# Level-0 step of the block inverse: whole-head matmuls, one full-bank PSUM layout, and the P0 scratch moved into the decay buffer

A Trainium2 kernel in raw Bass, reviewed for correctness before it was run.

## The reference

~~~python
import numpy as np
import jax
import jax.numpy as jnp
def _softmax(x, axis=-1):
    return jax.nn.softmax(x, axis=axis)
def _gelu(x):
    return jax.nn.gelu(x, approximate=True)
def _silu(x):
    return jax.nn.silu(x)
def _sigmoid(x):
    return jax.nn.sigmoid(x)
def _layernorm(x, axis=-1, eps=1e-05):
    m = jnp.mean(x, axis=axis, keepdims=True)
    v = jnp.var(x, axis=axis, keepdims=True)
    return (x - m) / jnp.sqrt(v + eps)
def _scatter_add(tgt, idx, src, axis=0):
    return tgt.at[idx].add(src)
def _segment_sum(src, seg, n):
    return jax.ops.segment_sum(src, seg, n)
kernel_name = 'mk_prb_d1_jaxref_r8_8d8976'
def setup_inputs(seed: int=0):
    np.random.seed(seed)
    _w = jnp.asarray
    def _L0_attn_setup():
        import jax, jax.numpy as jnp
        import numpy as np
        B, T, DM, H, DH = (4, 256, 128, 16, 64)
        DI = H * DH
        CLIP = 1.0
        LN_EPS = 1e-05
        key = jax.random.key(seed)
        ks = jax.random.split(key, 9)
        def xav(k, shape):
            lim = float(np.sqrt(6.0 / (shape[0] + shape[1])))
            return jax.random.uniform(k, shape, jnp.float32, -lim, lim)
        def kai(k, shape):
            lim = float(1.0 / np.sqrt(shape[1]))
            return jax.random.uniform(k, shape, jnp.float32, -lim, lim)
        return {'x': jax.random.normal(ks[0], (B, T, DM), jnp.float32), 'Wq': xav(ks[1], (DI, DM)), 'Wk': xav(ks[2], (DI, DM)), 'Wv': xav(ks[3], (DI, DM)), 'Wa': kai(ks[4], (DI, DM)), 'ba': jnp.full((DI,), 3.0, jnp.float32), 'Wb': kai(ks[5], (H, DM)), 'bb': jnp.zeros((H,), jnp.float32), 'Wg': kai(ks[6], (H, DM)), 'bg': jnp.zeros((H,), jnp.float32), 'WaR': kai(ks[7], (DI, DM)), 'baR': jnp.full((DI,), 3.0, jnp.float32), 'Wo': xav(ks[8], (DM, DI)), 'ln_w': jnp.ones((DM,), jnp.float32), 'ln_b': jnp.zeros((DM,), jnp.float32)}
    _L0_attn_in = _L0_attn_setup()
    def _L0_ffn_setup():
        import jax, jax.numpy as jnp
        import numpy as np
        D_IN, D_HID = (128, 512)
        def _ternary(key, shape):
            return jax.random.randint(key, shape, -1, 2).astype(jnp.float32)
        def _tlin(x, w, s):
            return jnp.einsum('bsi,oi->bso', x, w) * s
        key = jax.random.key(seed)
        ks = jax.random.split(key, 12)
        inv = lambda fan: 1.0 / np.sqrt(fan).astype(np.float32)
        return {'x': jax.random.normal(ks[0], (4, 256, D_IN), dtype=jnp.float32), 'w1_w': _ternary(ks[1], (D_HID, D_IN)), 'w1_s': jax.random.uniform(ks[2], (D_HID,), dtype=jnp.float32) * inv(D_IN), 'w2_w': _ternary(ks[3], (D_HID, D_IN)), 'w2_s': jax.random.uniform(ks[4], (D_HID,), dtype=jnp.float32) * inv(D_IN), 'h1_w': _ternary(ks[5], (D_HID, D_HID)), 'h1_s': jax.random.uniform(ks[6], (D_HID,), dtype=jnp.float32) * inv(D_HID), 'h2_w': _ternary(ks[7], (D_HID, D_HID)), 'h2_s': jax.random.uniform(ks[8], (D_HID,), dtype=jnp.float32) * inv(D_HID), 'w3_w': _ternary(ks[9], (D_IN, D_HID)), 'w3_s': jax.random.uniform(ks[10], (D_IN,), dtype=jnp.float32) * inv(D_HID)}
    _L0_ffn_in = _L0_ffn_setup()
    _d = {'L0_attn_x': _L0_attn_in['x'], 'L0_attn_Wq': _L0_attn_in['Wq'], 'L0_attn_Wk': _L0_attn_in['Wk'], 'L0_attn_Wv': _L0_attn_in['Wv'], 'L0_attn_Wa': _L0_attn_in['Wa'], 'L0_attn_ba': _L0_attn_in['ba'], 'L0_attn_Wb': _L0_attn_in['Wb'], 'L0_attn_bb': _L0_attn_in['bb'], 'L0_attn_Wg': _L0_attn_in['Wg'], 'L0_attn_bg': _L0_attn_in['bg'], 'L0_attn_WaR': _L0_attn_in['WaR'], 'L0_attn_baR': _L0_attn_in['baR'], 'L0_attn_Wo': _L0_attn_in['Wo'], 'L0_attn_ln_w': _L0_attn_in['ln_w'], 'L0_attn_ln_b': _L0_attn_in['ln_b'], 'L0_ffn_w1_w': _L0_ffn_in['w1_w'], 'L0_ffn_w1_s': _L0_ffn_in['w1_s'], 'L0_ffn_w2_w': _L0_ffn_in['w2_w'], 'L0_ffn_w2_s': _L0_ffn_in['w2_s'], 'L0_ffn_h1_w': _L0_ffn_in['h1_w'], 'L0_ffn_h1_s': _L0_ffn_in['h1_s'], 'L0_ffn_h2_w': _L0_ffn_in['h2_w'], 'L0_ffn_h2_s': _L0_ffn_in['h2_s'], 'L0_ffn_w3_w': _L0_ffn_in['w3_w'], 'L0_ffn_w3_s': _L0_ffn_in['w3_s']}
    _x0 = _d['L0_attn_x']
    _d['L0_attn_x'] = jax.random.normal(jax.random.fold_in(jax.random.key(seed), 1), (16, 256, 128), dtype=_x0.dtype)
    del _x0
    return _d
def reference(L0_attn_x, L0_attn_Wq, L0_attn_Wk, L0_attn_Wv, L0_attn_Wa, L0_attn_ba, L0_attn_Wb, L0_attn_bb, L0_attn_Wg, L0_attn_bg, L0_attn_WaR, L0_attn_baR, L0_attn_Wo, L0_attn_ln_w, L0_attn_ln_b, L0_ffn_w1_w, L0_ffn_w1_s, L0_ffn_w2_w, L0_ffn_w2_s, L0_ffn_h1_w, L0_ffn_h1_s, L0_ffn_h2_w, L0_ffn_h2_s, L0_ffn_w3_w, L0_ffn_w3_s):
    def _L0_attn_ref(x, Wq, Wk, Wv, Wa, ba, Wb, bb, Wg, bg, WaR, baR, Wo, ln_w, ln_b):
        import jax, jax.numpy as jnp
        import numpy as np
        B, T, DM, H, DH = (4, 256, 128, 16, 64)
        DI = H * DH
        CLIP = 1.0
        LN_EPS = 1e-05
        Bs, Ts, _ = x.shape
        residual = x
        mu = jnp.mean(x, -1, keepdims=True)
        var = jnp.mean((x - mu) ** 2, -1, keepdims=True)
        xn = (x - mu) / jnp.sqrt(var + LN_EPS) * ln_w + ln_b
        q = (xn @ Wq.T).reshape(Bs, Ts, H, DH)
        k = (xn @ Wk.T).reshape(Bs, Ts, H, DH)
        v = (xn @ Wv.T).reshape(Bs, Ts, H, DH)
        alpha = jax.nn.sigmoid(xn @ Wa.T + ba).reshape(Bs, Ts, H, DH)
        aR = jax.nn.sigmoid(xn @ WaR.T + baR).reshape(Bs, Ts, H, DH)
        beta = jax.nn.sigmoid(xn @ Wb.T + bb)
        gamma = jax.nn.sigmoid(xn @ Wg.T + bg)
        tm = lambda a: jnp.moveaxis(a, 1, 0)
        xs = (tm(q), tm(k), tm(v), tm(alpha), tm(aR), tm(beta), tm(gamma))
        S0 = jnp.zeros((Bs, H, DH, DH), x.dtype)
        def step(carry, inp):
            S, R = carry
            q_t, k_t, v_t, a_t, aR_t, b_t, g_t = inp
            kn = k_t / jnp.maximum(jnp.linalg.norm(k_t, axis=-1, keepdims=True), 1e-12)
            pred = jnp.einsum('bhji,bhj->bhi', S, kn)
            r = jnp.clip(v_t - pred, -CLIP, CLIP)
            S = a_t[..., None] * S
            kp = jnp.einsum('bhd,bhde->bhe', kn, S)
            S = S + b_t[..., None, None] * kn[..., None] * (v_t - kp)[..., None, :]
            o = jnp.einsum('bhji,bhj->bhi', S, q_t)
            R = aR_t[..., None] * R
            kpR = jnp.einsum('bhd,bhde->bhe', kn, R)
            R = R + g_t[..., None, None] * kn[..., None] * (r - kpR)[..., None, :]
            o = o + jnp.einsum('bhji,bhj->bhi', R, q_t)
            return ((S, R), o)
        _, os = jax.lax.scan(step, (S0, S0), xs)
        out = jnp.moveaxis(os, 0, 1).reshape(Bs, Ts, DI) @ Wo.T
        return out + residual
    def _L0_ffn_ref(x, w1_w, w1_s, w2_w, w2_s, h1_w, h1_s, h2_w, h2_s, w3_w, w3_s):
        import jax, jax.numpy as jnp
        import numpy as np
        D_IN, D_HID = (128, 512)
        def _ternary(key, shape):
            return jax.random.randint(key, shape, -1, 2).astype(jnp.float32)
        def _tlin(x, w, s):
            return jnp.einsum('bsi,oi->bso', x, w) * s
        h = jax.nn.silu(_tlin(x, w1_w, w1_s)) * _tlin(x, w2_w, w2_s)
        h = jax.nn.gelu(_tlin(h, h1_w, h1_s), approximate=False)
        h = jax.nn.gelu(_tlin(h, h2_w, h2_s), approximate=False)
        return _tlin(h, w3_w, w3_s)
    x = L0_attn_x
    xn = _layernorm(x, axis=-1)
    x = x + _L0_attn_ref(xn, L0_attn_Wq, L0_attn_Wk, L0_attn_Wv, L0_attn_Wa, L0_attn_ba, L0_attn_Wb, L0_attn_bb, L0_attn_Wg, L0_attn_bg, L0_attn_WaR, L0_attn_baR, L0_attn_Wo, L0_attn_ln_w, L0_attn_ln_b) + _L0_ffn_ref(xn, L0_ffn_w1_w, L0_ffn_w1_s, L0_ffn_w2_w, L0_ffn_w2_s, L0_ffn_h1_w, L0_ffn_h1_s, L0_ffn_h2_w, L0_ffn_h2_s, L0_ffn_w3_w, L0_ffn_w3_s)
    return x
_drawn_inputs = setup_inputs
def setup_inputs(seed=0):
    import zlib
    import numpy as np
    out = dict(_drawn_inputs(seed))
    spreads = {'L0_attn_ba': (3.0, 0.2),
     'L0_attn_bb': (0.0, 0.1),
     'L0_attn_bg': (0.0, 0.1),
     'L0_attn_baR': (3.0, 0.2),
     'L0_attn_ln_w': (1.0, 0.2),
     'L0_attn_ln_b': (0.0, 0.1)}
    factors = {}
    for name, (base, spread) in spreads.items():
        noise = np.random.default_rng([zlib.crc32(name.encode()), seed]).standard_normal(out[name].shape)
        drawn = base * np.exp(spread * noise) if base else spread * noise
        out[name] = jnp.asarray(drawn.astype(out[name].dtype))
    for name, factor in factors.items():
        out[name] = (out[name] * factor).astype(out[name].dtype)
    return out
~~~

## The kernel before

This version passed the check below.

Parts that the change does not touch are left out, as marked.

~~~python
import math
from contextlib import ExitStack
import numpy as np
import concourse.bass as bass
from concourse import mybir
F32 = mybir.dt.float32
I32 = mybir.dt.int32
ALU = mybir.AluOpType
ACT = mybir.ActivationFunctionType
AX = mybir.AxisListType
P = 128
B, T, DM = 16, 256, 128
H, DH = 16, 64
DI = H * DH
HID = 512
NBLK = B * T // P
QD = H // 4
NQ = B * QD
LAST = NQ - 1
C = 64
NCH = T // C
SUB = 32
MID = SUB // 2 - 1
BASE = 16
NM = 2 * NCH * 2
RING = 4
EPS = 1e-5
NORM_MIN2 = 1e-24
NORM_SHIFT = 20
EXP_MAX = 180.0
FFN_TOK = 512
GROUPS = B * T // FFN_TOK
LANE_STEPS = 2 * (BASE - 1) + 1
OPS = 6
LANE_W = BASE * SUB
LANE_RUN = LANE_W - BASE
WCOLS = 5 * 256
KF_S, QF_S, KP_S, KF_R, QF_R = range(5)
M_ID, M_BD, M_TRI, M_Z0, M_Z1 = 0, 128, 256, 448, 480
NCONST = 512
SEMAPHORES = {
# ... lines 42 to 89 left out
def delta_rule_layer(nc, x, win, woT, wbg_in, bbg_in, nb_in, lnw, lnb,
                     w1T, w2T, h1T, h2T, w3T, s1, s2, sh1, sh2, s3, consts, out):
    ctx = ExitStack()
    with ctx:
        def sb(name, cols, dt=F32, rows=P):
            return ctx.enter_context(nc.sbuf_tensor(name, [rows, cols], dt))
        bank = [ctx.enter_context(nc.psum_tensor(f"bank{i}", [P, 512], F32)) for i in range(8)]
        s = {name: ctx.enter_context(nc.semaphore(name)) for name in SEMAPHORES}
# ... lines 98 to 103 left out
        acc = sb("acc", B * T)
        betas = sb("betas", NM * NQ)
        wbg = sb("wbg", 2 * H)
        ident = cst[:, M_ID:M_ID + P]
        def v3(ap, a):
            return ap.rearrange("p (a c) -> p a c", a=a)
        def v4(ap, a, b):
            return ap.rearrange("p (a b c) -> p a b c", a=a, b=b)
        block = ctx.enter_context(nc.Block())
        with ExitStack() as pa:
            def sa(name, cols):
                return pa.enter_context(nc.sbuf_tensor(name, [P, cols], F32))
            bsum = sa("bsum", 16 * NQ)
            xnT = sa("xnT", B * T)
            xa = sa("xa", B * T)
# ... lines 119 to 132 left out
        with ExitStack() as pb:
            def sbb(name, cols, rows=P):
                return pb.enter_context(nc.sbuf_tensor(name, [rows, cols], F32))
            def ring(name, n, cols):
                return [sbb(f"{name}{i}", cols) for i in range(n)]
            wt = sbb("wt", WCOLS)
            wo = sbb("wo", 2 * DM)
            rst = sbb("rst", 2 * T)
            q = sbb("q", 2 * T)
            n2 = sbb("n2", 2 * T)
            kn = sbb("kn", 2 * T)
            ksq = kn
            ea = sbb("ea", 4 * T)
            ea1 = sbb("ea1", 2 * (T - C))
            dk = sbb("dk", 4 * T + 2 * T + NM)
            cum = sbb("cum", 4 * T)
            erel = sbb("erel", 4 * T)
            ek = sbb("ek", 4 * T + 2 * T + NM)
            efull = sbb("efull", 4 * (T - C))
            Kt = sbb("Kt", NM * 96)
            kend = sbb("kend", 4 * (T - C))
            kq = sbb("kq", 5 * 2 * T)
            KQF = ring("KQF", RING, 5 * 2 * (T - C))
            dec = ring("dec", RING, NM)
            vt = ring("vt", RING, 2 * T)
            kendT = ring("kendT", 3, 4 * (T - C))
            AS = ring("AS", 3, NCH * 2 * 3 * C)
            AR = ring("AR", 3, NCH * 2 * 2 * C)
            lane_n = sbb("lane_n", LANE_W)
            lane_x = sbb("lane_x", LANE_W)
            lane_t = sbb("lane_t", 64)
            lane_id = sbb("lane_id", BASE * BASE)
            XF = sbb("XF", NM * C)
            Zf = ring("Zf", 2, NM * C)
            P0 = sbb("P0", NM * BASE)
            Xc = sbb("Xc", NM * SUB)
            P1 = Xc
            Sst = ring("Sst", 2, P)
            Rst = ring("Rst", 2, P)
            wS = ring("wS", 2, P)
            yS = ring("yS", 2, P)
            wR = ring("wR", 2, P)
            yR = ring("yR", 2, P)
            rS = ring("rS", 2, P)
            rT = sbb("rT", P)
            oS = sbb("oS", 2 * T)
        n_dram = nc.dram_tensor("n_dram", (2, 4, NM, SUB, SUB), F32).ap()
        x_dram = nc.dram_tensor("x_dram", (2, 4, NM, SUB, SUB), F32).ap()
        PA0, PA1, PR0, PR1, IV, SB, RB, OB = bank
        hd = [slice(h * DH, (h + 1) * DH) for h in range(2)]
        def kqf(n, kind, p, c):
            o = (kind * 2 + p) * (T - C) + (c - 1) * C
            return KQF[n % RING][:, o:o + C]
        def prod(n, y, c, p, kind):
            o = ((c * 2 + p) * (3 - y) + kind) * C
            return (AS, AR)[y][n % 3][:, o:o + C]
        def zf(n, y, c, p):
            m = y * 2 * NCH + c * 2 + p
            return Zf[n % 2][:, m * C:(m + 1) * C]
        def pc(t, p):
            return t[:, p * DH:(p + 1) * DH]
        def on(n):
# ... lines 195 to 199 left out
        def _(sp):
# ... lines 201 to 205 left out
            for h in range(2):
                sp.dma_start(bbg[hd[h], :], bbg_in[h].partition_broadcast(DH)).then_inc(s["ld_small"], 16)
            sp.dma_start(nba[:, :], nb_in).then_inc(s["ld_small"], 16)
            sp.dma_start(w1[:, :], w1T).then_inc(s["ld_ffn"], 16)
# ... lines 210 to 216 left out
            sp.wait_ge(s["ready"], 2)
            sp.dma_start(x_dram.rearrange("r e m a b -> (r e m) (a b)"), XF[:, :]).then_inc(s["x_zeroed"], 16)
            def load_weights(n):
                need(sp, "v_ps", n)
# ... lines 221 to 241 left out
            def blocks_out(n, y):
# ... lines 243 to 245 left out
                for e in range(4):
                    quad, cols = slice(e * SUB, (e + 1) * SUB), slice(e % 2 * SUB, (e % 2 + 1) * SUB)
                    src = (AS, AR)[y][n % 3][quad, :].rearrange("p (m k t) -> p m k t", m=2 * NCH, t=C)[:, :, 0, cols]
                    sp.dma_start(n_dram[n % 2, e, y * 2 * NCH:(y + 1) * 2 * NCH].rearrange("m s t -> s m t"), src).then_inc(s["n_out"], 16)
            def lanes_in(n):
                need(sp, "n_out", (n + 1) * 8 * 16)
# ... lines 252 to 279 left out
        def _(pe):
# ... lines 281 to 299 left out
            with pe.Fori(0, GROUPS) as gi:
                for o in range(4):
                    if o >= 2:
                        pe.wait_ge(s["h1_sb"], gi * 4 + (o - 1))
                    pe.matmul(bank[2 * (o % 2)][:, :], w1[:, o * P:(o + 1) * P], xnT[:, bass.ds(gi * FFN_TOK, FFN_TOK)], start=True, stop=True)
                    pe.matmul(bank[2 * (o % 2) + 1][:, :], w2[:, o * P:(o + 1) * P], xnT[:, bass.ds(gi * FFN_TOK, FFN_TOK)], start=True, stop=True).then_inc(s["up_ps"], 1)
                for o in range(4):
                    if o == 0:
# ... lines 308 to 334 left out
            def project_kq(n):
# ... lines 336 to 342 left out
                for p in range(2):
                    ins = pe.matmul(PA1[:, p * T:(p + 1) * T], wcol(0, p), xh(n), start=True, stop=True)
                ins.then_inc(s["q_ps"], 1)
            def project_a(n):
                need(pe, "q_sb", n + 1)
                for p in range(2):
                    ins = pe.matmul(PA1[:, p * T:(p + 1) * T], wcol(2, p), xh(n), start=True, stop=True)
                ins.then_inc(s["a_ps"], 1)
            def norms(n):
                need(pe, "k_sq", n + 1)
                need(pe, "er_sb", n + 1)
                pe.matmul(PA1[:, :], cst[:, M_BD:M_BD + P], ksq[:, :], start=True, stop=True).then_inc(s["n2_ps"], 1)
            def project_r(n):
                need(pe, "ea_sb", n + 1)
                for p in range(2):
                    ins = pe.matmul(PA1[:, p * T:(p + 1) * T], wcol(3, p), xh(n), start=True, stop=True)
                ins.then_inc(s["r_ps"], 1)
            def project_v(n):
                need(pe, "n2_cl", n + 1)
                for c in range(NCH):
                    for h in range(2):
                        ins = pe.matmul(PA1[hd[h], c * P:(c + 1) * P], xh(n)[:, c * C:(c + 1) * C], wt[:, 4 * 256 + h * P:4 * 256 + (h + 1) * P],
                                        start=True, stop=True)
                ins.then_inc(s["v_ps"], 1)
            def turn_kend(n):
                need(pe, "kend", n + 1)
                need(pe, "kn", min(n + 2, NQ))
                need(pe, "vt_sb", min(n + 2, NQ))
                for y in range(2):
                    for m in range(6):
                        for h in range(2):
                            ins = pe.matmul((PA0, PA1)[y][hd[h], m * DH:(m + 1) * DH], kend[hd[h], (y * 6 + m) * C:(y * 6 + m + 1) * C],
                                            ident[hd[h], hd[h]], start=True, stop=True)
                    ins.then_inc(s["kT_ps"], 1)
            def products(n, g):
                y, chunks = (0, (g,)) if g < NCH else (1, (2 * (g - NCH), 2 * (g - NCH) + 1))
                kinds, kq_first = (3, 0) if y == 0 else (2, 3)
                dst = (PR0, PR1)[g % 2]
                need(pe, "kq", n + 1)
                need(pe, "kdiag", n + 1)
                need(pe, "kfar", n + 1)
                need(pe, "pr_sb", OPS * n + g - 1)
                for ci, c in enumerate(chunks):
                    for p in range(2):
                        m = (y * 2 + p) * NCH + c
                        o = (ci * 2 + p) * kinds * C
                        for i in range(2):
                            for h in range(2):
                                rhs = v3(kq[hd[h], :], 5)[:, kq_first:kq_first + kinds, p * T + c * C + i * SUB:p * T + c * C + (i + 1) * SUB]
                                ins = pe.matmul(v3(dst[hd[h], o:o + kinds * C], kinds)[:, :, i * SUB:(i + 1) * SUB],
                                                Kt[hd[h], m * 96 + i * SUB:m * 96 + i * SUB + C], rhs, start=True, stop=True)
                ins.then_inc(s["pr_ps"], 1)
            def level0_nx(n):
                need(pe, "x_in", (n + 1) * 4 * 16)
                need(pe, "n_sb", 2 * n + 2)
                need(pe, "z1", n)
                need(pe, "acc_add", n - 1)
                for y in range(2):
                    for c in range(NCH):
                        for p in range(2):
                            m = y * 2 * NCH + c * 2 + p
                            for e in range(4):
                                r = slice(e * SUB, (e + 1) * SUB)
                                ins = pe.matmul(IV[r, m * BASE:(m + 1) * BASE], prod(n, y, c, p, 0)[r, e % 2 * SUB:(e % 2 + 1) * SUB],
                                                XF[r, m * C + e % 2 * SUB:m * C + e % 2 * SUB + BASE], start=True, stop=True)
                ins.then_inc(s["nx0"], 1)
            def level0_zd(n):
                need(pe, "p0_sb", n + 1)
                need(pe, "zt", n + 1)
                for m in range(NM):
                    for e in range(4):
                        r = slice(e * SUB, (e + 1) * SUB)
                        o = m * C + e % 2 * SUB + BASE
                        ins = pe.matmul(IV[e * SUB:e * SUB + BASE, 256 + m * BASE:256 + (m + 1) * BASE], P0[r, m * BASE:(m + 1) * BASE],
                                        Zf[n % 2][r, o:o + BASE], start=True, stop=True)
                ins.then_inc(s["zd0"], 1)
            def level1_nx(n):
                need(pe, "xc", n + 1)
                for y in range(2):
                    for c in range(NCH):
                        for p in range(2):
                            m = y * 2 * NCH + c * 2 + p
                            for h in range(2):
                                r, t = slice(h * C, h * C + SUB), slice(h * C + SUB, (h + 1) * C)
                                ins = pe.matmul(IV[t, m * SUB:(m + 1) * SUB], prod(n, y, c, p, 0)[r, SUB:C], Xc[r, m * SUB:(m + 1) * SUB],
                                                start=True, stop=True)
                ins.then_inc(s["nx1"], 1)
            def level1_zd(n):
                need(pe, "p1_sb", n + 1)
                for m in range(NM):
                    for h in range(2):
                        r, t = slice(h * C, h * C + SUB), slice(h * C + SUB, (h + 1) * C)
                        ins = pe.matmul(IV[r, m * SUB:(m + 1) * SUB], P1[t, m * SUB:(m + 1) * SUB], Zf[n % 2][t, m * C + SUB:(m + 1) * C],
                                        start=True, stop=True)
                ins.then_inc(s["zd1"], 1)
            def s_w(n, c):
                need(pe, "ss_sb", 3 * n + c)
                need(pe, "sr_sub", 4 * n + c)
                need(pe, "kfull", n + 1)
                for p in range(2):
                    for h in range(2):
                        ins = pe.matmul(pc(SB, p)[hd[h], :], kqf(n, KF_S, p, c)[hd[h], :], pc(Sst[c % 2], p)[hd[h], :], start=True, stop=True)
                ins.then_inc(s["sw_ps"], 1)
            def s_y(n, c):
# ... lines 447 to 454 left out
                for p in range(2):
                    for h in range(2):
                        ins = pe.matmul(SB[hd[h], P + p * DH:P + (p + 1) * DH], zf(n, 0, c, p)[hd[h], :], pc(w, p)[hd[h], :], start=True, stop=True)
                ins.then_inc(s["sy_ps"], 1)
            def s_s(n, c):
                need(pe, "sy_sb", 4 * n + c + 1)
                need(pe, "kT_sb", 2 * n + 2)
                for p in range(2):
                    for h in range(2):
                        o = (p * 3 + c) * C
                        ins = pe.matmul(SB[hd[h], 2 * P + p * DH:2 * P + (p + 1) * DH], kendT[n % 3][hd[h], o:o + C], pc(yS[c % 2], p)[hd[h], :],
                                        start=True, stop=True)
                ins.then_inc(s["ss_ps"], 1)
            def s_o(n, c):
# ... lines 469 to 471 left out
                for p in range(2):
                    for h in range(2):
                        o = OB[hd[h], c * P + p * C:c * P + (p + 1) * C]
                        pe.matmul(o, pc(yS[c % 2], p)[hd[h], :], prod(n, 0, c, p, 1)[hd[h], :], start=(c == 0 and p == 0), stop=False, skip_group_check=True)
                    if c:
                        for h in range(2):
                            o = OB[hd[h], c * P + p * C:c * P + (p + 1) * C]
                            pe.matmul(o, pc(Sst[c % 2], p)[hd[h], :], kqf(n, QF_S, p, c)[hd[h], :], start=False, stop=False, skip_group_check=True)
            def s_p(n, c):
# ... lines 481 to 626 left out
        def _(dve):
# ... lines 628 to 641 left out
            for i, (src, cen, dst) in enumerate(((xa, xc, xc), (xc, sq, sq))):
                link(dve.tensor_reduce(mean, n3(src), axis=AX.X, op=ALU.add))
                link(dve.tensor_scalar(mean, mean, 1.0 / DM, None, ALU.mult))
                dve.tensor_tensor(n3(cen), n3(src), bc(mean), ALU.subtract).then_inc(s["x_ready"], 1)
                dve.wait_ge(s["x_ready"], i + 1)
                dve.wait_ge(s["xc_sq"], i + 1)
# ... lines 648 to 658 left out
            for n in range(2):
                dve.tensor_tensor(v3(bsum[:, n * 512:(n + 1) * 512], 32), v3(bank[n][:, :], 32),
                                  bbg[:, :].unsqueeze(1).to_broadcast([P, 32, 4 * QD]), ALU.add).then_inc(s["bg_add"], 1)
            dve.wait_ge(s["acc_init"], 1)
            dve.wait_ge(s["ld_ffn"], 16 * 10)
            dve.drain().then_inc(s["ffn_added"], 1)
            with dve.Fori(0, GROUPS) as gi:
# ... lines 666 to 669 left out
                dve.wait_ge(s["down_ps"], gi + 1)
                dve.tensor_tensor(v3(dn[:, :], 4), v3(bank[4][:, :], 4), s3b[:, :].unsqueeze(1).to_broadcast([P, 4, DM]), ALU.mult).then_inc(s["down_used"], 1)
                dve.wait_ge(s["down_used"], gi + 1)
                av = acc[:, bass.ds(gi * FFN_TOK, FFN_TOK)]
# ... lines 674 to 685 left out
            def clamp_s(n):
                need(dve, "ea_sb", n + 1)
                dve.tensor_scalar(ea[:, 0:2 * T], ea[:, 0:2 * T], EXP_MAX, None, ALU.min).then_inc(s["cl_s"], 1)
            def clamp_r(n):
                need(dve, "er_sb", n + 1)
                dve.tensor_scalar(ea[:, 2 * T:], ea[:, 2 * T:], EXP_MAX, None, ALU.min).then_inc(s["cl_r"], 1)
            def clamp_norms(n):
                need(dve, "n2_ps", n + 1)
# ... lines 694 to 700 left out
            def running_sums(n, y):
                need(dve, ("ls_sb", "lr_sb")[y], n + 1)
                if y == 0:
                    need(dve, "e_full", n)
                    need(dve, "dfar", n)
                o = slice(y * 2 * T, (y + 1) * 2 * T)
                dve.tensor_tensor_scan(cum[:, o], rst[:, :], dk[:, o], 0.0, ALU.mult, ALU.add).then_inc(s["cum"], 1)
            def from_anchors(n):
                need(dve, "cum", 2 * n + 2)
                cv = cum[:, :].rearrange("p (g t) -> p g t", t=SUB)
                dve.tensor_tensor(dk[:, 0:4 * T].rearrange("p (g t) -> p g t", t=SUB), cv,
                                  cv[:, :, MID:MID + 1].to_broadcast([P, 2 * NM, SUB]), ALU.subtract).then_inc(s["dm"], 1)
            def both(t):
                return t[:, :].unsqueeze(1).to_broadcast([P, 2, 2 * T])
            def scale_blocks(n, y):
                need(dve, "pr_sb", OPS * n + (NCH, OPS)[y])
                nv = (AS, AR)[y][n % 3][:, :].rearrange("p (c r k t) -> p c r k t", c=NCH, r=2, t=C)[:, :, :, 0, :]
                bv = betas[:, n * NM + y * 8:n * NM + y * 8 + 8].rearrange("p (r c) -> p c r", r=2).unsqueeze(3).to_broadcast([P, NCH, 2, C])
                dve.tensor_tensor(nv, nv, bv, ALU.mult).then_inc(s["n_sb"], 1)
            def own_half(n):
                need(dve, "e_k", n + 1)
                need(dve, "kn", n + 1)
                need(dve, "pr_ps", OPS * n)
                need(dve, "kend", n)
                for y in range(2):
                    ins = dve.tensor_tensor(v4(Kt[:, y * 8 * 96:(y + 1) * 8 * 96], 8, 3)[:, :, 0:3:2, :], v4(ek[:, y * 2 * T:(y + 1) * 2 * T], 8, 2), v4(kn[:, :], 8, 2), ALU.mult)
                ins.then_inc(s["kdiag"], 1)
            def operands_k(n):
                need(dve, "e_rel", n + 1)
                need(dve, "kn", n + 1)
                need(dve, "pr_ps", OPS * n)
                dve.tensor_tensor(v3(kq[:, :], 5)[:, 0:4:3, :], v3(erel[:, :], 2), both(kn), ALU.mult).then_inc(s["kk"], 1)
            def operands_q(n):
                need(dve, "q_sb", n + 1)
                dve.tensor_tensor(v3(kq[:, :], 5)[:, 1:5:3, :], v3(erel[:, :], 2), both(q), ALU.mult)
            def operands_prev(n):
                need(dve, "kk", n + 1)
                kv = v3(kq[:, :], 5)
                dve.scalar_tensor_tensor(out=kv[:, 2], in0=ea[:, 0:2 * T], scalar=1.0, in1=kv[:, 0], op0=ALU.add, op1=ALU.mult).then_inc(s["kq"], 1)
            def mask_products(n, g):
                need(dve, "pr_ps", OPS * n + g + 1)
                src = (PR0, PR1)[g % 2]
                if g < NCH:
                    dst, kinds, reps = AS[n % 3][:, g * 6 * C:(g + 1) * 6 * C], 3, 2
                else:
                    dst, kinds, reps = AR[n % 3][:, (g - NCH) * 8 * C:(g - NCH + 1) * 8 * C], 2, 4
                mask = cst[:, M_TRI:M_TRI + kinds * C].bitcast(I32).unsqueeze(1).to_broadcast([P, reps, kinds * C])
                dve.copy_predicated(v3(dst, reps), mask, v3(src[:, 0:reps * kinds * C], reps)).then_inc(s["pr_sb"], 1)
            def turn_inverse(n):
                need(dve, "x_in", (n + 1) * 4 * 16)
                need(dve, "ry_ps", 4 * (n - 1))
                dve.transpose(Zf[n % 2][:, :], XF[:, :]).then_inc(s["zt"], 1)
            def level0(n):
                need(dve, "zd0", n + 1)
                need(dve, "zt", n + 1)
                mask = v3(cst[:, M_Z0:M_Z0 + SUB].bitcast(I32), 2).unsqueeze(1).to_broadcast([P, NM, 2, BASE])
                src = v3(IV[:, 256:512], NM).unsqueeze(2).to_broadcast([P, NM, 2, BASE])
                zv = Zf[n % 2][:, :].rearrange("p (m i e t) -> p m i e t", m=NM, i=2, e=2)[:, :, :, 1, :]
                dve.copy_predicated(zv, mask, src).then_inc(s["z0"], 1)
            def turn_level0(n):
                need(dve, "z0", n + 1)
                need(dve, "nx1", n)
                dve.transpose(v3(Xc[:, :], NM), v3(Zf[n % 2][:, :], NM)[:, :, 0:SUB]).then_inc(s["xc"], 1)
            def level1(n):
                need(dve, "zd1", n + 1)
                mask = cst[:, M_Z1:M_Z1 + SUB].bitcast(I32).unsqueeze(1).to_broadcast([P, NM, SUB])
                dve.copy_predicated(v3(Zf[n % 2][:, :], NM)[:, :, SUB:], mask, v3(IV[:, :], NM)).then_inc(s["z1"], 1)
            def s_right(n, c):
                need(dve, "sw_ps", 3 * n + c)
                dve.tensor_tensor(wS[c % 2][:, :], vt[n % RING][:, c * P:(c + 1) * P], SB[:, 0:P], ALU.subtract).then_inc(s["sw_sb"], 1)
            def s_state(n, c):
                need(dve, "ss_ps", 3 * n + c + 1)
                if c == 0:
                    dve.tensor_copy(Sst[1][:, :], SB[:, 2 * P:3 * P]).then_inc(s["ss_sb"], 1)
                else:
                    need(dve, "ss_sb", 3 * n + c)
                    need(dve, "e_full", n + 1)
                    for p in range(2):
                        ins = dve.scalar_tensor_tensor(out=pc(Sst[(c + 1) % 2], p), in0=pc(Sst[c % 2], p), scalar=dec[n % RING][:, p * NCH + c:p * NCH + c + 1],
                                                       in1=SB[:, 2 * P + p * DH:2 * P + (p + 1) * DH], op0=ALU.mult, op1=ALU.add)
                    ins.then_inc(s["ss_sb"], 1)
            def s_clip(n, c):
                need(dve, "sp_ps", 4 * n + c + 1)
                dve.tensor_tensor(rT[:, :], vt[n % RING][:, c * P:(c + 1) * P], SB[:, 3 * P:4 * P], ALU.subtract).then_inc(s["sr_sub"], 1)
                need(dve, "sr_sub", 4 * n + c + 1)
                dve.tensor_scalar(rS[c % 2][:, :], rT[:, :], 1.0, -1.0, ALU.min, ALU.max).then_inc(s["r_sb"], 1)
            def r_right(n, c):
                need(dve, "rw_ps", 3 * n + c)
# ... lines 789 to 801 left out
            def s_solved(n, c):
                need(dve, "sy_ps", 4 * n + c + 1)
                bv = betas[:, n * NM + 0 + c:n * NM + 0 + c + 5:4]
                dve.tensor_tensor(v3(yS[c % 2][:, :], 2), v3(SB[:, P:2 * P], 2), bv.unsqueeze(2).to_broadcast([P, 2, DH]), ALU.mult).then_inc(s["sy_sb"], 1)
            def r_solved(n, c):
                need(dve, "ry_ps", 4 * n + c + 1)
                bv = betas[:, n * NM + 8 + c:n * NM + 8 + c + 5:4]
                dve.tensor_tensor(v3(yR[c % 2][:, :], 2), v3(RB[:, P:2 * P], 2), bv.unsqueeze(2).to_broadcast([P, 2, DH]), ALU.mult).then_inc(s["ry_sb"], 1)
            def add_out(n):
                need(dve, "out_ps", n + 1)
                need(dve, "acc_add", n)
                t = acc[:, (n % B) * T:(n % B + 1) * T]
                dve.tensor_tensor(t, t, IV[:, 0:T], ALU.add).then_inc(s["acc_add"], 1)
            def body(k):
                a, b, l, d, e = on(k + 3), on(k + 2), on(k + 1), on(k), on(k - 1)
# ... lines 817 to 902 left out
        def _(pool):
            def far(n):
# ... lines 905 to 908 left out
                pool.tensor_tensor(v3(dk[:, 4 * T:6 * T], NM), cm[:, :, 0:SUB], anchor.to_broadcast([P, NM, SUB]), ALU.subtract)
                pool.tensor_tensor(v3(dk[:, 6 * T:], NM), anchor, cm[:, :, C - 1:C], ALU.subtract).then_inc(s["dfar"], 1)
            def against_state(n):
                r = n % RING
# ... lines 913 to 927 left out
            def far_half(n):
# ... lines 929 to 932 left out
                pool.tensor_tensor(v4(Kt[:, :], 2, 8)[:, :, :, SUB:2 * SUB], v4(ek[:, 4 * T:6 * T], 2, 8),
                                   v3(kn[:, :], 8)[:, :, 0:SUB].unsqueeze(1).to_broadcast([P, 2, 8, SUB]), ALU.mult).then_inc(s["kfar"], 1)
            def to_end(n):
                need(pool, "kdiag", n + 1)
                need(pool, "kfar", n + 1)
                need(pool, "kT_ps", 2 * n)
                pool.tensor_tensor(v4(kend[:, :], 4, 3), v4(Kt[:, :], 4, NCH)[:, :, 0:3, SUB:],
                                   v3(ek[:, 6 * T:], 4)[:, :, 0:3].unsqueeze(3).to_broadcast([P, 4, 3, C]), ALU.mult).then_inc(s["kend"], 1)
            def small_inverses(n):
                L = P
                done = n * LANE_STEPS
                need(pool, "x_out", n * 2 * 16)
                pool.tensor_copy(v3(lane_x[:, :], BASE)[:, :, 0:BASE], v3(lane_id[:, :], BASE)).then_inc(s["lane_step"], 1)
                need(pool, "n_in", (n + 1) * 2 * 16)
                xv = v3(lane_x[:, :], BASE)[:, :, 0:BASE]
                for m in range(BASE - 1):
# ... lines 949 to 951 left out
                    pool.tensor_tensor(tv, lane_n[:, m * SUB + m + 1:m * SUB + BASE].unsqueeze(2).to_broadcast([L, rows, m + 1]),
                                       xv[:, m, 0:m + 1].unsqueeze(1).to_broadcast([L, rows, m + 1]), ALU.mult).then_inc(s["lane_step"], 1)
                    need(pool, "lane_step", done + 2 * m + 2)
                    pool.tensor_tensor(xv[:, m + 1:, 0:m + 1], xv[:, m + 1:, 0:m + 1], tv, ALU.subtract).then_inc(s["lane_step"], 1)
# ... lines 956 to 975 left out
        def _(act):
            def stats(i, src, dst):
                act.wait_ge(s["x_ready"], i + 1)
                act.activation(dst[:, :], src[:, :], ACT.Square).then_inc(s["xc_sq"], 1)
                act.wait_ge(s["stat_ready"], i + 1)
                act.activation(st[:, 2 * NBLK:3 * NBLK], st[:, NBLK:2 * NBLK], ACT.Sqrt, bias=small[:, 2:3]).then_inc(s["rstd_sq"], 1)
# ... lines 982 to 984 left out
            for norm in range(2):
                for gr in range(8):
                    act.wait_ge(s["xnT_ps"], 8 * norm + gr + 1)
                    if norm == 0:
                        act.activation(xnT[:, gr * 512:(gr + 1) * 512], bank[gr][:, :], ACT.Copy).then_inc(s["xnT_sb"], 1)
                    else:
                        act.activation(xhT[:, gr * 512:(gr + 1) * 512], bank[gr][:, :], ACT.Identity, scale=lnp[:, 0:1], bias=lnp[:, 1:2]).then_inc(s["xnT_sb"], 1)
            for n in range(2):
                act.wait_ge(s["bg_add"], n + 1)
                src = bsum[:, n * 512:(n + 1) * 512].rearrange("p (b c g r) -> p g b c r", b=B // 2, c=NCH, g=QD)
                dst = betas[:, :].rearrange("p (g b r c) -> p g b c r", g=QD, b=B, r=4)
                for g in range(QD):
                    ins = act.activation(dst[:, g, n * (B // 2):(n + 1) * (B // 2)], src[:, g], ACT.Sigmoid)
            ins.then_inc(s["bg_ready"], 1)
            act.wait_ge(s["bg_ready"], 1)
            act.wait_ge(s["ld_ffn"], 16 * 10)
            with act.Fori(0, GROUPS) as gi:
                for o in range(4):
                    act.wait_ge(s["up_ps"], gi * 4 + o + 1)
                    act.activation(silu[:, o * FFN_TOK:(o + 1) * FFN_TOK], bank[2 * (o % 2)][:, :], ACT.Silu, scale=sc[:, o:o + 1]).then_inc(s["silu_sb"], 1)
                for o in range(4):
                    act.wait_ge(s["g1_ps"], gi * 4 + o + 1)
                    act.activation(hB[:, o * FFN_TOK:(o + 1) * FFN_TOK], bank[4 + o % 2][:, :], ACT.Gelu, scale=sc[:, 8 + o:9 + o]).then_inc(s["g1_sb"], 1)
                for o in range(4):
                    act.wait_ge(s["g2_ps"], gi * 4 + o + 1)
                    act.activation(hA[:, o * FFN_TOK:(o + 1) * FFN_TOK], bank[6 + o % 2][:, :], ACT.Gelu, scale=sc[:, 12 + o:13 + o]).then_inc(s["g2_sb"], 1)
            act.wait_ge(s["ready"], 2)
            act.wait_ge(s["nba"], 1)
            def squares(n):
                need(act, "k_ps", n + 1)
                for name in ("kfull", "kfar", "kdiag", "kk"):
                    need(act, name, n)
                act.activation(ksq[:, :], PA0[:, :], ACT.Square).then_inc(s["k_sq"], 1)
            def copy_q(n):
                need(act, "q_ps", n + 1)
                need(act, "kq", n)
                need(act, "kfull", n)
                act.activation(q[:, :], PA1[:, :], ACT.Copy).then_inc(s["q_sb"], 1)
            def gate(n, y):
                need(act, ("a_ps", "r_ps")[y], n + 1)
                if y == 0:
                    need(act, "kq", n)
                    need(act, "kfull", n)
                for p in range(2):
                    col = (n // B) * 4 + y * 2 + p
                    ins = act.activation(ea[:, (y * 2 + p) * T:(y * 2 + p + 1) * T], PA1[:, p * T:(p + 1) * T], ACT.Exp, scale=-1.0, bias=nba[:, col:col + 1])
                ins.then_inc(s[("ea_sb", "er_sb")[y]], 1)
            def log_decay(n, y):
                need(act, ("cl_s", "cl_r")[y], n + 1)
                o = slice(y * 2 * T, (y + 1) * 2 * T)
                act.activation(dk[:, o], ea[:, o], ACT.Ln, bias=small[:, 0:1]).then_inc(s[("ls_sb", "lr_sb")[y]], 1)
            def norms(n):
                need(act, "n2_cl", n + 1)
                act.activation(n2[:, :], n2[:, :], ACT.Ln, scale=float(2 ** NORM_SHIFT)).then_inc(s["rn_ln"], 1)
                need(act, "rn_ln", n + 1)
                act.activation(n2[:, :], n2[:, :], ACT.Exp, scale=-0.5, bias=small[:, 1:2]).then_inc(s["rn_sb"], 1)
            def copy_v(n):
                need(act, "v_ps", n + 1)
                need(act, "sr_sub", 4 * (n - RING + 1))
                act.activation(vt[n % RING][:, :], PA1[:, :], ACT.Copy).then_inc(s["vt_sb"], 1)
            def from_begin(n):
                need(act, "cum", 2 * n + 2)
                need(act, "kfull", n)
                need(act, "rs_sb", 3 * (n - RING + 1))
                act.activation(dec[n % RING][:, :], v3(cum[:, :], NM)[:, :, C - 1], ACT.Exp, scale=-1.0)
                act.activation(v3(efull[:, :], 4), v3(cum[:, :], 4)[:, :, C:], ACT.Exp, scale=-1.0).then_inc(s["e_full"], 1)
            def from_anchor(n):
                need(act, "dm", n + 1)
                need(act, "kq", n)
                act.activation(erel[:, :], dk[:, 0:4 * T], ACT.Exp, scale=-1.0).then_inc(s["e_rel"], 1)
            def to_anchor(n):
                need(act, "dfar", n + 1)
                need(act, "kdiag", n)
                need(act, "kend", n)
                act.activation(ek[:, :], dk[:, :], ACT.Exp).then_inc(s["e_k"], 1)
            def copy_kend(n):
                need(act, "rs_ps", 3 * (n - 2))
                for y in range(2):
                    need(act, "kT_ps", 2 * n + y + 1)
                    act.activation(kendT[n % 3][:, y * 2 * (T - C):(y + 1) * 2 * (T - C)], (PA0, PA1)[y][:, 0:2 * (T - C)], ACT.Copy).then_inc(s["kT_sb"], 1)
            def level0(n):
                need(act, "nx0", n + 1)
                act.activation(P0[:, :], IV[:, 0:NM * BASE], ACT.Copy, scale=-1.0).then_inc(s["p0_sb"], 1)
            def level1(n):
                need(act, "nx1", n + 1)
                act.activation(P1[:, :], IV[:, :], ACT.Copy, scale=-1.0).then_inc(s["p1_sb"], 1)
            def copy_out(n):
                need(act, "o_ps", n + 1)
                need(act, "out_ps", n)
                act.activation(oS[:, :].rearrange("p (r c t) -> p c r t", r=2, c=NCH), v4(OB[:, :], NCH, 2), ACT.Copy).then_inc(s["o_sb"], 1)
            def body(k):
                a, b, l, d, e = on(k + 3), on(k + 2), on(k + 1), on(k), on(k - 1)
                if a:
                    squares(k + 3)
                if e:
                    copy_out(k - 1)
                if a:
                    copy_q(k + 3)
                if a:
                    gate(k + 3, 0)
                    gate(k + 3, 1)
                if a:
                    log_decay(k + 3, 0)
                    log_decay(k + 3, 1)
                if a:
                    norms(k + 3)
                    from_begin(k + 3)
                if a:
                    from_anchor(k + 3)
                if a:
# ... lines 1095 to 1104 left out
def kernel(**inputs):
# ... lines 1106 to 1127 left out
    for name, w in arrays.items():
        w = np.ascontiguousarray(w)
        feed[f"in_{name}"] = w
        args.append(nc.dram_tensor(f"in_{name}", w.shape, _mybir.dt.from_np(w.dtype), kind="ExternalInput").ap())
    out = nc.dram_tensor("out_y", (B * T, DM), F32, kind="ExternalOutput").ap()
# ... lines 1133 to 1136 left out
~~~

## The change

The first merge of the triangular inverse ran four 32-row matmuls per block in both of its products. The change runs one 64-row matmul per head instead, relying on the zero off-diagonal blocks of `XF` and `Zf` and on the existing predicate mask to discard the extra results. That halves the matmul count of both products. The wider `P0` operand takes no new SBUF: it lives in the first 4T columns of `dk`, between the last decay exponent of one quad and the log-decay of the next, with waits added to guard that window.

~~~diff
--- before.py
+++ after.py
@@ -163,9 +163,9 @@
             lane_t = sbb("lane_t", 64)
             lane_id = sbb("lane_id", BASE * BASE)
             XF = sbb("XF", NM * C)
             Zf = ring("Zf", 2, NM * C)
-            P0 = sbb("P0", NM * BASE)
+            P0 = dk
             Xc = sbb("Xc", NM * SUB)
             P1 = Xc
             Sst = ring("Sst", 2, P)
             Rst = ring("Rst", 2, P)
@@ -400,22 +400,19 @@
                 for y in range(2):
                     for c in range(NCH):
                         for p in range(2):
                             m = y * 2 * NCH + c * 2 + p
-                            for e in range(4):
-                                r = slice(e * SUB, (e + 1) * SUB)
-                                ins = pe.matmul(IV[r, m * BASE:(m + 1) * BASE], prod(n, y, c, p, 0)[r, e % 2 * SUB:(e % 2 + 1) * SUB],
-                                                XF[r, m * C + e % 2 * SUB:m * C + e % 2 * SUB + BASE], start=True, stop=True)
+                            for h in range(2):
+                                ins = pe.matmul(IV[hd[h], m * SUB:(m + 1) * SUB], prod(n, y, c, p, 0)[hd[h], :],
+                                                v4(XF[hd[h], :], NM, 2)[:, m, :, 0:BASE], start=True, stop=True)
                 ins.then_inc(s["nx0"], 1)
             def level0_zd(n):
                 need(pe, "p0_sb", n + 1)
                 need(pe, "zt", n + 1)
                 for m in range(NM):
-                    for e in range(4):
-                        r = slice(e * SUB, (e + 1) * SUB)
-                        o = m * C + e % 2 * SUB + BASE
-                        ins = pe.matmul(IV[e * SUB:e * SUB + BASE, 256 + m * BASE:256 + (m + 1) * BASE], P0[r, m * BASE:(m + 1) * BASE],
-                                        Zf[n % 2][r, o:o + BASE], start=True, stop=True)
+                    for h in range(2):
+                        ins = pe.matmul(IV[hd[h], m * SUB:(m + 1) * SUB], P0[hd[h], m * C:(m + 1) * C],
+                                        v4(Zf[n % 2][hd[h], :], NM, 2)[:, m, :, BASE:], start=True, stop=True)
                 ins.then_inc(s["zd0"], 1)
             def level1_nx(n):
                 need(pe, "xc", n + 1)
                 for y in range(2):
@@ -753,9 +750,9 @@
             def level0(n):
                 need(dve, "zd0", n + 1)
                 need(dve, "zt", n + 1)
                 mask = v3(cst[:, M_Z0:M_Z0 + SUB].bitcast(I32), 2).unsqueeze(1).to_broadcast([P, NM, 2, BASE])
-                src = v3(IV[:, 256:512], NM).unsqueeze(2).to_broadcast([P, NM, 2, BASE])
+                src = v4(IV[:, :], NM, 2)
                 zv = Zf[n % 2][:, :].rearrange("p (m i e t) -> p m i e t", m=NM, i=2, e=2)[:, :, :, 1, :]
                 dve.copy_predicated(zv, mask, src).then_inc(s["z0"], 1)
             def turn_level0(n):
                 need(dve, "z0", n + 1)
@@ -1030,8 +1027,9 @@
                     ins = act.activation(ea[:, (y * 2 + p) * T:(y * 2 + p + 1) * T], PA1[:, p * T:(p + 1) * T], ACT.Exp, scale=-1.0, bias=nba[:, col:col + 1])
                 ins.then_inc(s[("ea_sb", "er_sb")[y]], 1)
             def log_decay(n, y):
                 need(act, ("cl_s", "cl_r")[y], n + 1)
+                need(act, "zd0", n - 2)
                 o = slice(y * 2 * T, (y + 1) * 2 * T)
                 act.activation(dk[:, o], ea[:, o], ACT.Ln, bias=small[:, 0:1]).then_inc(s[("ls_sb", "lr_sb")[y]], 1)
             def norms(n):
                 need(act, "n2_cl", n + 1)
@@ -1063,9 +1061,11 @@
                     need(act, "kT_ps", 2 * n + y + 1)
                     act.activation(kendT[n % 3][:, y * 2 * (T - C):(y + 1) * 2 * (T - C)], (PA0, PA1)[y][:, 0:2 * (T - C)], ACT.Copy).then_inc(s["kT_sb"], 1)
             def level0(n):
                 need(act, "nx0", n + 1)
-                act.activation(P0[:, :], IV[:, 0:NM * BASE], ACT.Copy, scale=-1.0).then_inc(s["p0_sb"], 1)
+                need(act, "e_k", min(n + 3, NQ))
+                need(act, "e_rel", min(n + 3, NQ))
+                act.activation(v4(P0[:, 0:NM * C], NM, 2)[:, :, :, 0:BASE], v4(IV[:, :], NM, 2), ACT.Copy, scale=-1.0).then_inc(s["p0_sb"], 1)
             def level1(n):
                 need(act, "nx1", n + 1)
                 act.activation(P1[:, :], IV[:, :], ACT.Copy, scale=-1.0).then_inc(s["p1_sb"], 1)
             def copy_out(n):
~~~

## The check

The check is the build for the chip, then a run in the instruction-level simulator with its race detector on. The run must end, and the outputs must be finite and agree with the reference within bounds. The ways it can end:

A. it passes
B. a data race: two accesses to the same memory (SBUF, PSUM or DRAM) that nothing orders, a PSUM bank conflict among them
C. a semaphore race: a wait that different increments can meet, or an increment or clear that is not ordered with a wait and can change what the wait sees
D. deadlock or hang: instructions wait on each other for ever, whether the build finds the cycle, the simulator stops, or the run times out
E. NaN or inf turns up in an output or on the way
F. wrong values: finite, but they differ from the reference by more than the check allows
G. a read of memory that was never written or still holds another tile's data, or an access out of bounds
H. the build refuses the kernel: no space, an operand or instruction that the hardware rules do not allow, or a check of the builder such as low-precision accumulation
I. the chip stops the program with an error

## The review, before the run

**Algebra.**
- `level0_nx` now computes `N^T X` over all 64 rows, with rhs columns (i, 0:16).
- `XF` off-diagonal blocks must be zero. `turn_inverse` already turns all of `XF` into `Zf`, block by block, and `s_y` reads `Zf` as 64x64, so the earlier passing version relied on the zeros of the lower-left blocks; the upper-right ones are filled by `level1` before `s_y` reads them.
- Column group i of the product is therefore fed only by rows 32i to 32i+15. It may carry cross-block rows, since N[0:16, 32:64] is nonzero.
- In `level0_zd`, `Zf` columns (i, 16:32) are nonzero only on rows 32i+16 to 32i+31, so those cross rows are multiplied by zero.
- Output row 32i+b at column group i is the old 16x16 result.
- Rows 16..31 of each quadrant and mismatched column groups are junk. `copy_predicated` drops them under `M_Z0`, which already had to separate the two i values because the old source was broadcast over i.

**Stale columns in P0.**
- The activation writes only `[:, :, :, 0:BASE]`, but the matmul reads all 64 columns per block.
- The rest is `dk` data left by `from_anchors`. It is written before first use, because `level0(0)` waits for `e_k` >= 3.
- It is finite because `ea` is clamped to 180 and sums restart per chunk. Each stale column reaches only its own masked output row.

**Ownership of dk[:, 0:1024].**
- NM*C = 1024 = 4T, so Pool's `far` columns from 4T on are disjoint.
- The waits fit `level0(k+1)` and `log_decay(k+3)` both sitting in body k. Then `level0(k+1)` waits for `e_k` and `e_rel` >= k+4, so both exponent reads for k+3 are done.
- The next writer, `log_decay(k+4)`, waits `need(act, "zd0", n - 2)`, that is zd0 >= k+2, which means `level0_zd(k+1)` has read P0. Both y halves carry the wait.
- `from_anchors(k+4)` follows through `ls_sb`/`lr_sb` and `cum`.
- PE's read of columns DVE wrote is ordered by `dm`, then ACT, then `p0_sb`.
- The previous P0 read, `level0_zd(k)`, precedes `nx0` of k+1 in PE order.

**Counts.**
- `zd0`, `p0_sb` and `nx0` still rise once per n.
- For n <= 2 the new `zd0` target is at most 0. At the tail `min(n + 3, NQ)` caps at 64, the final value of `e_k` and `e_rel`. No semaphore gains a second incrementer.

**Deadlock.**
- `log_decay(k+3)` now depends on PE work of body k-1, which needs only ACT work of earlier bodies.
- The place that deserves the least trust is the ACT body order. `level0(k+1)` must come after `to_anchor(k+3)` in program order, or ACT waits for its own later increment.
- The visible part of `body` shows `from_anchor(k + 3)` with no `level0` before it. The calls to `to_anchor` and `level0` are in omitted lines. The chosen window makes sense only if `to_anchor` comes first.

**IV bank.**
- Both products now use columns 0..511. `level0_zd` overwrites after `p0_sb`, so ACT's read is finished.
- DVE reads after `zd0`. `level1_nx` waits `xc`, which follows `z0`.
- `level0_nx` still waits `z1` and `acc_add`, covering DVE's earlier whole-bank read and the output projection. No engine pair is newly concurrent.
- Every element that ACT and DVE read is now written. Each matmul has `start=True`, and the two heads write different quadrants.

**AS/AR reads.**
- The 64x64 read of kind 0 touches the lower-left block, which the mask never writes. It needs the initial zero fill of the whole ring. `s_o` reads kind 1 as a full 64x64 of the same buffers, so a whole-buffer fill is very likely.
- `scale_blocks` covers all 64 columns, and `n_sb` orders it before PE.

**Shapes.**
- `v4(XF, NM, 2)` gives [64, 16, 2, 32], and the slice gives 2x16 = 32 columns against a [64, 32] output. Element counts agree though ranks differ; a builder requiring equal ranks would refuse it, but that is unlikely.
- The activation and predicated copy have matching [128, 16, 2, 16] shapes. The 64-row tile positions match those used in `s_w` and `s_y`.

Chances: A 82%, B 3%, C 1%, D 7%, E 2%, F 2%, G 1%, H 2%, I 0%.

Forecast: A

## The result

The version passed the check. It also gave the right result on a Trainium2 chip.

## An earlier try

An earlier version of this change failed with a data race:

~~~text
RaceCondition: Single-core race (core 0)
WRITE(dk) without proper synchronization with prior op READ(dk) which is Activation instruction #169, but this WRITE is only synchronized with Activation instructions through #165.
Prior Instruction I-48442 : ACT Activation wait:S[kq]>=2 out=[dt.float32@erel_set:[[1024, 128], [1, 1024]]] in=[dt.float32@dk_set:[[1552, 128], [1, 1024]], 0, -1, 0] func=ActivationFunctionType.Exp  update:S[e_rel]++1
Current Instruction I-48450 : ACT Activation wait:S[nx0]>=1 out=[dt.float32@dk_set:[[1552, 128], [32, 32], [1, 16]]] in=[dt.float32@bank4_set:[[512, 128], [1, 512]], 0, -1, 0] func=ActivationFunctionType.Copy  update:S[p0_sb]++1
~~~

From that version to this one:

~~~diff
--- before.py
+++ after.py
@@ -1056,18 +1056,20 @@
                 need(act, "kend", n)
                 act.activation(ek[:, :], dk[:, :], ACT.Exp).then_inc(s["e_k"], 1)
             def copy_kend(n):
                 need(act, "rs_ps", 3 * (n - 2))
                 for y in range(2):
                     need(act, "kT_ps", 2 * n + y + 1)
                     act.activation(kendT[n % 3][:, y * 2 * (T - C):(y + 1) * 2 * (T - C)], (PA0, PA1)[y][:, 0:2 * (T - C)], ACT.Copy).then_inc(s["kT_sb"], 1)
             def level0(n):
                 need(act, "nx0", n + 1)
+                need(act, "e_k", min(n + 3, NQ))
+                need(act, "e_rel", min(n + 3, NQ))
                 act.activation(v4(P0[:, 0:NM * C], NM, 2)[:, :, :, 0:BASE], v4(IV[:, :], NM, 2), ACT.Copy, scale=-1.0).then_inc(s["p0_sb"], 1)
             def level1(n):
                 need(act, "nx1", n + 1)
                 act.activation(P1[:, :], IV[:, :], ACT.Copy, scale=-1.0).then_inc(s["p1_sb"], 1)
             def copy_out(n):
                 need(act, "o_ps", n + 1)
                 need(act, "out_ps", n)
                 act.activation(oS[:, :].rearrange("p (r c t) -> p c r t", r=2, c=NCH), v4(OB[:, :], NCH, 2), ACT.Copy).then_inc(s["o_sb"], 1)
             def body(k):
~~~

## Which parts matter

Each of these was run through the same check:

- the change without its part at lines 404 to 407 (from `for e in range(4):`) of the kernel before: gave wrong values ("output 0 (16, 256, 128): relative error 5.155e-02 (under 2e-2 is asked for); farthest at (0, 130, 51): -1.8535314798355103 for -0.7809094190597534")
- the change without its part at lines 413 to 417 (from `for e in range(4):`) of the kernel before: gave wrong values ("output 0 (16, 256, 128): relative error 2.925e-01 (under 2e-2 is asked for); farthest at (13, 190, 53): -5.787722587585449 for 1.3603929281234741")
- the change without its part at lines 1067 to 1067 (from `act.activation(P0[:, :], IV[:, 0:NM * BASE], ACT.Copy, scale=-1.0).the`) of the kernel before: was refused by the build ("AssertionError: activation free size mismatch: AP[0] has 1552 elements per partition, AP[1] has 256 elements per partition /   line 972, in delta_rule_layer: @block.scalar /   line 1102, in _: body(k)")

## Why

**The new owner of `dk`.** `P0 = dk` makes ACT's `level0` write 16 of every 32 columns in 0..1023 (NM*C = 4T = 1024). `from_anchor` and `to_anchor`, also on ACT, have just read those columns. The earlier try decides this place, because it differs from the passing version only in the two waits.

In its report the reader waits `S[kq]>=2` and raises `e_rel`. `from_anchor(n)` waits for kq at n, so this is `from_anchor(2)`. The writer waits `S[nx0]>=1`, which is `level0(0)`. The read precedes the write on one engine, yet the detector held the write ordered only through ACT instruction #165, while the read is #169.

`need(act, "e_rel", min(n + 3, NQ))` asks for 3 at n = 0, the value that `from_anchor(2)` raises. `need(act, "e_k", min(n + 3, NQ))` does the same for `to_anchor(2)`, which reads all of `dk`. ACT does not hang, so `to_anchor(n+2)` and `from_anchor(n+2)` come before `level0(n)`.

Small slips here (none run):
- `n + 2` in both waits would leave `from_anchor(2)` uncovered at n = 0.
- Without `min`, `level0(62)` would wait for 65, and the count ends at NQ = 64.

**The next writer of `dk`.** `log_decay(n)` overwrites the columns that PE reads as P0. `need(act, "zd0", n - 2)` means `level0_zd(n-3)` has finished. The wait is safe from a cycle because it stops there. With `n - 1`, `log_decay(2)` would wait for `level0_zd(0)`. That needs `level0(0)`, which now needs `from_anchor(2)`, which needs `log_decay(2)` through `cum` and `dm` (not run).

**P0 against its previous reader.** `level0_nx(n)` waits `need(pe, "z1", n)`. That count follows `zd1`, `xc`, `z0` and so `zd0` of n-1. ACT's wait on `nx0` therefore carries the end of the earlier P0 read. This also covers the last quads, where no `log_decay` is left.

**The wider products.** For column group i, only rows 32i..32i+15 of `XF` feed the first product. In the second, only rows 32i+16..32i+31 of `Zf` are nonzero. Output row 32i+b (b from 0 to 15) at group i is thus the old 16x16 result. Cross-block terms and stale `dk` columns land in places that `M_Z0` does not copy. This needs finite values wherever zeros multiply them, including the lower-left block of `AS` and `AR`, which `mask_products` does not write. No fill of that block is printed; the finite, correct output agrees with one in the omitted lines.

**The common layout.** NM*SUB = 512 fills the IV bank.
- With the old first product, results sit 16 columns per block in the lower half, while ACT reads 32 per block over the whole bank. That run gave relative error 5.155e-02.
- With the old second product, PE reads P0 with the old stride and writes columns 256..511, while DVE reads the whole bank. That run gave 2.925e-01.
- With the old ACT line, `P0[:, :]` means all 1552 columns of `dk`, and the build refused it. That part also held the two waits, so this run says nothing about them.

**Not settled.** No run drops `e_k` alone, `e_rel` alone, the `zd0` wait, or the new `src` of DVE's `level0`. Speed is not shown.

## On a chip

This version also gave the right result on a Trainium2 chip, but a right result there does not cover every timing. Overlap on the shared IV bank would matter there: the Trainium skill (PSUM — Partial Sum Buffer) says two engines on one bank and quadrant at once raise an error and can return wrong data. The check counts a PSUM bank conflict as a data race, and it reported none for this version. Whether the earlier try's race would show on a chip is not shown.

## The review in hindsight

The forecast was right. The deciding step was the ownership window of `dk`: "`level0(k+1)` waits for `e_k` and `e_rel` >= k+4, so both exponent reads for k+3 are done", followed by the `zd0` count for the next writer. The earlier try confirms the first of these hazards; no run tests the `zd0` wait. Its report pairs `from_anchor(2)` with `level0(0)`, the pair that these numbers give for k = -1.

The doubt about ACT body order was well placed, since the calls are in omitted lines. The pass closes it.

One step has a second argument in the printed code. "The previous P0 read, `level0_zd(k)`, precedes `nx0` of k+1 in PE order" rests on order within PE, and it holds: the Trainium skill (TensorE: Matmul & The Clock Gate) says that matmuls complete in program order, and ACT waits on `nx0`, which a later matmul raises. The earlier try is a different case: there the detector found the ACT write tied to no increment at or after the read. The second argument is `need(pe, "z1", n)` in `level0_nx`, whose count follows `zd0` of the quad before. The review cites that wait only for the IV bank.

## What to carry to other kernels

When a scratch buffer is aliased onto another, list every reader and writer of the old owner, those on the writing engine included. In the earlier try the detector reported a race between two instructions of one engine, and the version with waits on `e_k` and `e_rel` passed. Count each new wait at the first and last trip, and check that the increment it asks for does not itself depend on the waiter. When a layout changes, change producer, evacuation and consumer together: leaving either product in the old layout gave wrong values here.
